# A change to a kernel

A Trainium2 kernel in raw Bass for eight cores. Each change is traced through the code before it is run; then its result is given, and at the end why.

## The inputs

From the reference program:

~~~python
kernel_name = 'mk_prb_d1_jaxref_2048_5a4065'
def setup_inputs(seed: int = 0):
    np.random.seed(seed)
    _w = jnp.asarray
    def _L0_attn_setup():
        import jax, jax.numpy as jnp
        import numpy as np
        NUM_HEADS = 16
        LN_EPS = 1e-05
        def _rope(x):
            S, D = (x.shape[-2], x.shape[-1])
            rot = D // 2
            inv_freq = 1.0 / 10000.0 ** (jnp.arange(0, rot, 2, dtype=jnp.float32) / rot)
            ang = jnp.arange(S, dtype=jnp.float32)[:, None] * inv_freq[None, :]
            ang = jnp.repeat(ang, 2, axis=-1)
            cos, sin = (jnp.cos(ang), jnp.sin(ang))
            xr, xp = (x[..., :rot], x[..., rot:])
            x1, x2 = (xr[..., 0::2], xr[..., 1::2])
            rot_half = jnp.stack((-x2, x1), axis=-1).reshape(xr.shape)
            xr = xr * cos + rot_half * sin
            return jnp.concatenate([xr, xp], axis=-1)
        key = jax.random.key(seed)
        k1, k2, k3 = jax.random.split(key, 3)
        B, S, D = (4, 2048, 2048)
        X = jax.random.normal(k1, (B, S, D), dtype=jnp.float32)
        ln_w = jnp.ones((D,), dtype=jnp.float32)
        ln_b = jnp.zeros((D,), dtype=jnp.float32)
        W_in = jax.random.normal(k2, (D, 3 * D), dtype=jnp.float32) * 0.02
        W_out = jax.random.normal(k3, (D, D), dtype=jnp.float32) * 0.02
        return {'X': X, 'ln_w': ln_w, 'ln_b': ln_b, 'W_in': W_in, 'W_out': W_out}
    _L0_attn_in = _L0_attn_setup()
    def _L0_ffn_setup():
        import jax, jax.numpy as jnp
        import numpy as np
        ZERO_POINT = 128.0
        def _dequant(wq, scale):
            return (wq.astype(jnp.float32) - ZERO_POINT) * scale[:, None]
        key = jax.random.key(seed)
        ks = jax.random.split(key, 7)
        H, I = (2048, 8192)
        B, S = (2, 2048)
        hidden_state = jax.random.normal(ks[0], (B, S, H), dtype=jnp.float32)
        gate_w = jax.random.randint(ks[1], (I, H), 0, 256, dtype=jnp.int32)
        up_w = jax.random.randint(ks[2], (I, H), 0, 256, dtype=jnp.int32)
        down_w = jax.random.randint(ks[3], (H, I), 0, 256, dtype=jnp.int32)
        gate_scale = jax.random.uniform(ks[4], (I,), dtype=jnp.float32) * 0.02
        up_scale = jax.random.uniform(ks[5], (I,), dtype=jnp.float32) * 0.02
        down_scale = jax.random.uniform(ks[6], (H,), dtype=jnp.float32) * 0.02
        return {'hidden_state': hidden_state, 'gate_w': gate_w, 'gate_scale': gate_scale, 'up_w': up_w, 'up_scale': up_scale, 'down_w': down_w, 'down_scale': down_scale}
    _L0_ffn_in = _L0_ffn_setup()
    _d = {
        "L0_attn_X": _L0_attn_in["X"],
        "L0_attn_ln_w": _L0_attn_in["ln_w"],
        "L0_attn_ln_b": _L0_attn_in["ln_b"],
        "L0_attn_W_in": _L0_attn_in["W_in"],
        "L0_attn_W_out": _L0_attn_in["W_out"],
        "L0_ffn_gate_w": _L0_ffn_in["gate_w"],
        "L0_ffn_gate_scale": _L0_ffn_in["gate_scale"],
        "L0_ffn_up_w": _L0_ffn_in["up_w"],
        "L0_ffn_up_scale": _L0_ffn_in["up_scale"],
        "L0_ffn_down_w": _L0_ffn_in["down_w"],
        "L0_ffn_down_scale": _L0_ffn_in["down_scale"],
    }
    _x0 = _d["L0_attn_X"]
    _d["L0_attn_X"] = jax.random.normal(jax.random.fold_in(jax.random.key(seed), 1), (4, 2048, 2048), dtype=_x0.dtype)
    del _x0
    return _d
~~~

## The kernel

This version passes the check below. Parts that the changes do not touch are left out, as marked.

~~~python
import math
from contextlib import ExitStack
import numpy as np
import ml_dtypes
import concourse.bass as bass
import concourse.mybir as mybir
from concourse.bass_utils import run_bass_kernel_spmd
F32 = mybir.dt.float32
BF16 = mybir.dt.bfloat16
F16 = mybir.dt.float16
AF = mybir.ActivationFunctionType
ALU = mybir.AluOpType
# ... lines 13 to 17 left out
NTO = 8
# ... lines 19 to 33 left out
PLACE = [{t: i for i, t in enumerate(ts)} for ts in TILES]
# ... lines 35 to 40 left out
def plan_of(p):
    work = []
    for i, (kind, t) in enumerate(TILES[p]):
# ... lines 44 to 58 left out
LATE = [8, 9] + EARLY + [3, 6] + list(range(10, 32))
# ... lines 60 to 63 left out
class Program:
    def __init__(self, nc, st):
# ... lines 66 to 70 left out
        din("wip", [24, 128, 4096], F32)
        din("wop", [4, 128, 8192], F32)
# ... lines 73 to 89 left out
        def at(name, shape, dtype, offset):
            return nc.alloc_sbuf_tensor_at(name, shape, dtype, offset=offset)
        c = 16512
        self.gsc = at("gsc_sb", [128, NI], F32, c)
        self.usc = at("usc_sb", [128, NI], F32, c + 256)
        self.ones_bb = at("ones_bb", [128, 128], BF16, c + 512)
        self.n128 = at("n128_c", [128, 1], F32, c + 768)
        self.dsc = at("dsc_sb", [128, ND], F32, c + 1792)
        self.rstd = at("rstd_sb", [128, NT], F32, c + 2816)
        self.nmr = at("nmr_sb", [128, NT], F32, c + 2880)
        self.r1p = at("r1p", [128, NT], F32, c + 2944)
        self.eps_c = at("eps_c", [128, 1], F32, c + 3008)
        self.lnw = at("lnw_sb", [128, ND], F32, c + 3072)
        self.lnb = at("lnb_sb", [128, ND], F32, c + 3136)
        self.pm = at("pm_sb", [128, 128], BF16, c + 3200)
        self.idf = at("idf_sb", [128, 128], F32, c + 3456)
        self.ones_f = at("ones_f", [128, 128], F32, c + 3968)
        self.bst = at("bst", [128, 4, 4, 6], F32, c + 4480)
        self.mv = at("mv", [128, NT, 2], F32, c + 4864)
        self.lnv = at("lnv", [128, NT], F32, c + 4992)
        self.rsq = at("rsq", [128, NT], F32, c + 5120)
        self.v1 = at("v1", [128, NT], F32, c + 5184)
        self.ln2 = at("ln2", [128, NT], F32, c + 5248)
        self.r2 = at("r2", [128, NT], F32, c + 5312)
        self.ir2 = at("ir2", [128, NT], F32, c + 5376)
        self.sc = at("sc", [128, NT], F32, c + 5440)
        self.nm = at("nm", [128, NT], F32, c + 5504)
        self.mx = at("mx", [128, 2, 6], F32, c + 5568)
        self.qm = at("qm", [128, 2], F32, c + 5632)
        self.km = at("km", [128, 2], F32, c + 5664)
        self.biasc = [at(f"biasc{i}", [128, 2], F32, c + 5696 + 32 * i) for i in range(2)]
        a = 22272
        self.xn2 = [at(f"xn2_{k}", [128, ND * 512], BF16, a + 16384 * k) for k in range(4)]
        self.cos = at("cos_sb", [128, S], F32, 87808)
        self.sin = at("sin_sb", [128, S], F32, 96000)
        self.k2 = [at(f"k2_{i}", [128, 2 * S], BF16, 104192 + 8192 * i) for i in range(2)]
# ... lines 126 to 132 stand in the diff
        self.rb = at("rb", [128, 512], F32, 206592)
        self.rraw = [at(f"rraw{i}", [128, 512], BF16, 208640 + 1024 * i) for i in range(2)]
        self.ra = [at(f"ra{i}", [128, 512], F32, 210688 + 2048 * i) for i in range(2)]
        self.rs = at("rs", [128, 512], F32, 214784)
        self.sqb = at("sqb", [128, 1024], BF16, 216832)
        self.ctx = [at(f"ctx{i}", [128, 2 * 1024], BF16, 218880 + 4096 * i) for i in range(2)]
        xt_at = [a + 32768, a + 40960, a + 49152, a + 57344, 177920, 186112, 194304, 112384,
                 a + 49152, a + 57344, 177920, 186112, 194304, 112384, 136960, 218880]
        self.xt = [at(f"xt{t}", [128, D], F32, o) for t, o in enumerate(xt_at)]
        self.xnst = [at("xnst0", [128, 8, 512], F16, 136960), at("xnst1", [128, 8, 512], F16, 218880)]
        self.bt = [at(f"bt{i}", [128, 128], F32, 202496 + 512 * i) for i in range(4)]
# ... lines 144 to 151 stand in the diff
        self.wbt = [at(f"wbt{i}", [128, 128], F32, 227072 + 512 * i) for i in range(4)]
        self.raw = [at(f"raw{i}", [128, 4096], F16, o) for i, o in enumerate((55040, 63232, a, a + 8192))]
        self.wsum = [at(f"wsum{i}", [128, 4096], F16, o) for i, o in enumerate((218880, 38656))]
        self.ca = [at(f"ca{i}", [128, 512], F32, 46848 + 2048 * i) for i in range(2)]
        self.cb = [at(f"cb{i}", [128, 512], F32, 50944 + 2048 * i) for i in range(2)]
        self.cc = at("cc", [128, 512], F32, 71424)
        self.hop = at("hop", [128, 7 * 512], BF16, 73472)
        self.h12 = at("h12", [128, 512], BF16, 80640)
        self.xtt = at("xtt", [128, 512], F32, 81664)
        self.hb = [at(f"hb{i}", [128, 7 * 2048], BF16, 153344 + 28672 * i) for i in range(2)]
        self.dw = [at(f"dw{i}", [128, 4096], F16, o) for i, o in enumerate(
            (55040, 63232, a, a + 8192, 38656, 46848, 71424, 79616))]
        self.da = [at(f"da{i}", [128, 512], F32, 210688 + 2048 * i) for i in range(2)]
        self.db = [at(f"db{i}", [128, 512], F32, 214784 + 2048 * i) for i in range(2)]
        self.dd = [at(f"dd{i}", [128, 512], F32, 218880 + 2048 * i) for i in range(2)]
        self.bank = [nc.alloc_psum_tensor(f"bank{i}", [128, 512], F32) for i in range(8)]
        b = self.bank
        self.pj = b[0:2]
        self.pst = b[2:6]
        self.psc = b[2:4]
        self.pcx = b[4:6]
        self.ptu = b[6]
        self.pmi = b[7]
        self.po = b[0:2]
        self.pgu = [b[2:4], b[4:6]]
        self.pdn = [[b[0:2], b[6:8]], [b[2:4], b[4:6]]]
        sem = lambda name: st.enter_context(nc.semaphore(name))
        self.s_const = [sem(f"s_const{i}") for i in range(9)]
        self.s_vconst = sem("s_vconst")
        self.s_ldx = [sem(f"s_ldx{i}") for i in range(16)]
        self.s_bs = sem("s_bs")
        self.s_mv = sem("s_mv")
        self.s_aself = sem("s_aself")
        self.s_vself = sem("s_vself")
        self.s_rs = sem("s_rs")
        self.s_v1 = sem("s_v1")
        self.s_r2 = sem("s_r2")
        self.s_sc = sem("s_sc")
        self.s_xha = sem("s_xha")
        self.s_xhp = sem("s_xhp")
        self.s_bt = sem("s_bt")
        self.s_bT = sem("s_bT")
        self.s_ri = sem("s_ri")
        self.s_tr = sem("s_tr")
# ... lines 196 to 203 stand in the diff
        self.s_ta = sem("s_ta")
        self.s_ts = sem("s_ts")
        self.s_ro = sem("s_ro")
        self.s_sq = sem("s_sq")
        self.s_nm = sem("s_nm")
        self.s_nr = sem("s_nr")
        self.s_bi = sem("s_bi")
        self.s_ms = sem("s_ms")
        self.s_ex = sem("s_ex")
        self.s_av = sem("s_av")
        self.s_sm = sem("s_sm")
        self.s_es = sem("s_es")
        self.s_dn = sem("s_dn")
        self.s_rc = sem("s_rc")
# ... lines 218 to 225 stand in the diff
        self.s_pp = sem("s_pp")
        self.s_poa = sem("s_poa")
        self.s_xl = [sem(f"s_xl{i}") for i in range(4)]
        self.s_r1p = sem("s_r1p")
        self.s_wbt = sem("s_wbt")
        self.s_wT = sem("s_wT")
        self.s_wr = sem("s_wr")
        self.s_xop = sem("s_xop")
        self.s_lr = [sem(f"s_lr{i}") for i in range(4)]
        self.s_gp = {k: sem(f"s_gp{k}") for k in ORDER}
        self.s_gcp = sem("s_gcp")
        self.s_sil = sem("s_sil")
        self.s_fin = sem("s_fin")
        self.s_h12 = sem("s_h12")
        self.s_ws = sem("s_ws")
        self.s_hop = sem("s_hop")
        self.s_hp = sem("s_hp")
        self.s_hst = sem("s_hst")
        self.s_xt = sem("s_xt")
        self.s_xa = sem("s_xa")
        self.s_dl = [sem(f"s_dl{i}") for i in range(8)]
        self.s_hl = [[sem(f"s_hl{i}_{k}") for k in range(7)] for i in range(2)]
        self.s_dc = sem("s_dc")
        self.s_dS = sem("s_dS")
        self.s_dp = {k: sem(f"s_dp{k}") for k in ORDER}
        self.s_dca = sem("s_dca")
        self.s_dcb = sem("s_dcb")
        self.s_dcd = sem("s_dcd")
        self.s_da11 = sem("s_da11")
        self.s_da12 = sem("s_da12")
        self.s_da21 = sem("s_da21")
        self.s_da22 = sem("s_da22")
        self.s_dpa = sem("s_dpa")
        self.s_dpb = sem("s_dpb")
        self.s_dpd = sem("s_dpd")
        self.s_st = sem("s_st")
        self.nv = 0
        self.na = 0
    def tile(self, i):
        return self.acc[:, i * 512:i * 512 + 512]
    def evicted(self, p, tile):
        return 28 * p + PLACE[p][tile] + 1
    def turned(self, p, tile):
        return 6 * p + TURNS[p].index(tile) + 1
    def sync(self, e):
        d = self.d
        self.load_x(e, 0)
        for i, (name, dst) in enumerate([("lnwc", self.lnw), ("lnbc", self.lnb), ("idf", self.idf)]):
# ... lines 274 to 286 stand in the diff
        self.spill_x(e, 0)
        e.wait_ge(self.s_tr, 32)
        for t in (10, 11, 12, 13):
            self.load_x(e, t)
        self.spill_x(e, 1)
        e.wait_ge(self.s_xd[0], 32)
# ... lines 293 to 333 stand in the diff
        e.wait_ge(self.s_po, 32)
        for m in range(2, 4):
            self.load_gu(e, m)
        for j in range(32):
            if j:
                e.wait_ge(self.s_xa, 3 * j)
            e.dma_start(out=self.xtt[:, :], in_=d["xtp"][j // 2, :, j % 2 * 512:j % 2 * 512 + 512]
                        ).then_inc(self.s_xt, 16)
            for m in (2 * j + 4, 2 * j + 5):
                if m < 64:
                    e.wait_ge(self.s_gp[4], m - 3)
                    self.load_gu(e, m)
            if j == 31:
                self.first_down(e)
            e.wait_ge(self.s_hop, 4 * j + 4)
            e.wait_ge(self.s_hp, 3 * j + 3)
            e.dma_start(out=d["hops"][j, :, :, :], in_=self.hop[:, :].rearrange("p (k t) -> p k t", k=7)
                        ).then_inc(self.s_hst, 16)
        e.wait_ge(self.s_gp[4], 64)
        e.wait_ge(self.s_xa, 96)
        for m in range(2, 64):
            if m >= 8:
                e.wait_ge(self.s_dp[4], m - 7)
            if m == 6:
                e.wait_ge(self.s_hst, 16 * 32)
            self.load_dw(e, m)
            part = m % 8 - 2
            if m == 2:
                e.wait_ge(self.s_hst, 16 * 8)
            if m < 8:
                for k in LATER[part]:
                    self.load_h(e, 1, k)
            elif m >= 18 and part >= 0:
                for k in LATER[part]:
                    e.wait_ge(self.s_dp[k], m - part - 10)
                    self.load_h(e, m // 8, k)
        for q in range(8):
            m = 56 + q
            e.wait_ge(self.s_da12, m + 1)
            e.wait_ge(self.s_dpa, m + 1)
            self.store(e, 2 * q)
            e.wait_ge(self.s_da21, m + 1)
            e.wait_ge(self.s_dpd, m + 1)
            self.store(e, 2 * q + 1)
        e.wait_ge(self.s_st, 16 * 16)
    def first_down(self, e):
        for m in range(2):
            self.load_dw(e, m)
        for k in (1, 2, 6, 5):
            e.wait_ge(self.s_gp[k], 64)
        e.wait_ge(self.s_hst, 16 * 4)
        for k in ORDER:
            self.load_h(e, 0, k)
    def load_dw(self, e, m):
        e.dma_start(out=self.dw[m % 8][:, 0:2048], in_=self.d["dwq"][m, :, :]).then_inc(self.s_dl[m % 8], 16)
    def load_h(self, e, r, k):
        e.dma_start(out=self.hb[r % 2][:, XOP[k] * 2048:XOP[k] * 2048 + 2048].rearrange("p (j t) -> p j t", j=4),
                    in_=self.d["hops"][4 * r:4 * r + 4, :, XOP[k], :].rearrange("j p t -> p j t")
                    ).then_inc(self.s_hl[r % 2][XOP[k]], 16)
    def store(self, e, cb):
        e.dma_start(out=self.d["out"][cb * 128:(cb + 1) * 128, :], in_=self.acc[:, cb * 1024:(cb + 1) * 1024]
# ... lines 395 to 407 stand in the diff
            e.dma_start(out=self.d["xns"][:, 8 * q:8 * q + 8, k * 512:(k + 1) * 512], in_=self.xnst[q][:, :, :]
# ... lines 409 to 423 stand in the diff
        self.first_tensor(e)
        self.attn_tensor(e)
        self.out_tensor(e)
        self.ffn_tensor(e)
    def first_tensor(self, e):
        e.wait_ge(self.s_const[2], 16)
        e.wait_ge(self.s_vconst, 4)
        for k in range(4):
            if k < 2:
                e.wait_ge(self.s_bt, 4 * k + 4)
                if k:
                    e.wait_ge(self.s_ri, k)
                for i in range(4):
                    m = e.transpose(self.pmi[:, i * 128:(i + 1) * 128], self.bt[i][:, :], self.idf[:, :])
                m.then_inc(self.s_bT, 1)
            if k == 0:
                e.wait_ge(self.s_xha, 4)
            else:
                e.wait_ge(self.s_xhp, 4 * k)
            for c in range(ND):
                n = 16 * k + c
                if n >= 4:
                    e.wait_ge(self.s_te, n - 3)
                    if n - 4 < 32:
                        e.wait_ge(self.s_tn, n - 3)
                for i in range(4):
                    m = e.transpose(self.pst[n % 4][:, i * 128:(i + 1) * 128],
                                    self.xt[4 * k + i][:, c * 128:(c + 1) * 128], self.idf[:, :])
                m.then_inc(self.s_tr, 1)
            for i, (kind, t) in enumerate(TILES[0]):
# ... lines 454 to 460 stand in the diff
                    self.proj_tensor(e, 0, i, c)
                if kind[1:] == "P":
                    self.turn_tensor(e, 0, TURNS[0].index((kind[0] + "R", t)))
                if kind == "V" and t in (8, 9, 10, 11):
                    for j in (2 * (t - 8), 2 * (t - 8) + 1):
                        self.norm_tensor(e, 0, j)
        for j in range(8, 12):
            self.norm_tensor(e, 0, j)
    def proj_tensor(self, e, p, i, c):
        kind, t = TILES[p][i]
        n = 28 * p + i
        if c == 0 and n >= 2:
            e.wait_ge(self.s_ev, n - 1)
        if kind == "V":
            m = e.matmul(self.pj[n % 2][:, 0:256],
                         self.xn2[t // 4][:, c * 512 + (t % 4) * 128:c * 512 + (t % 4) * 128 + 128],
                         self.wbf[2][:, c * 256:c * 256 + 256], start=(c == 0), stop=(c == ND - 1))
        else:
            half = 128 if kind[1] == "P" else 0
            m = e.matmul(self.pj[n % 2][:, :],
                         self.wbf[0 if kind[0] == "Q" else 1][:, c * 256 + half:c * 256 + half + 128],
                         self.xn2[t][:, c * 512:c * 512 + 512], start=(c == 0), stop=(c == ND - 1))
        if c == ND - 1:
            m.then_inc(self.s_pj, 1)
    def turn_tensor(self, e, p, r):
        n = 6 * p + r
        e.wait_ge(self.s_ev, self.evicted(p, TURNS[p][r]))
        if p == 0 and r == 0:
            e.wait_ge(self.s_const[3], 16)
        if n:
            e.wait_ge(self.s_ts, n)
        if p and r == 0:
# ... lines 493 to 499 left out
                e.wait_ge(self.s_nr, j)
            else:
                e.wait_ge(self.s_ri, 2)
        elif NORM_TURN[j]:
            if j == 4:
                e.wait_ge(self.s_ts, 6 * p + 6)
            else:
                e.wait_ge(self.s_nr, 12 * p + (j if j == 11 else j - 1))
        elif j in (0, 5):
            e.wait_ge(self.s_rc, 4 * (p - 1) + (1 if j == 0 else 2))
        else:
            e.wait_ge(self.s_nr, 12 * p + (j if j < 4 else j - 1))
        e.matmul(self.nbank(p, j)[:, :], self.ones_bb[:, :], self.sqb[:, (j % 2) * 512:(j % 2) * 512 + 512],
                 start=True, stop=True).then_inc(self.s_nm, 1)
    def nbank(self, p, j):
        return self.ptu if p and NORM_TURN[j] else self.pmi
    def attn_tensor(self, e):
        for n in range(64 * 8):
            g, s = n // 64, n % 64
            hh, qg, kb = s // 32, s // 16 % 2, s % 16
            if s == 0:
                e.wait_ge(self.s_ro, 6 * g + 6)
                e.wait_ge(self.s_ev, max(self.evicted(g, ("QP", 1)), self.evicted(g, ("KP", 3))))
            if n >= 2:
                e.wait_ge(self.s_ex, n - 1)
            else:
                e.wait_ge(self.s_te, 64)
            e.matmul(self.psc[n % 2][:, :], self.k2[g % 2][:, hh * 2048 + kb * 128:hh * 2048 + (kb + 1) * 128],
                     self.q2[g % 2][:, hh * 1024 + qg * 512:hh * 1024 + qg * 512 + 512],
                     start=True, stop=True).then_inc(self.s_ms, 1)
            if g < 7:
                p = g + 1
                for what in PLAN[p][s]:
# ... lines 533 to 543 stand in the diff
                    else:
                        self.norm_tensor(e, p, what[1])
            else:
                for k, h in FILL[s]:
                    self.early_tensor(e, k, h)
            if n >= 2:
                self.context_tensor(e, n - 2)
            if kb == DEN_STEP[g] and n >= 16:
                self.den_tensor(e, n // 16 - 1)
        self.context_tensor(e, 510)
        self.context_tensor(e, 511)
    def context_tensor(self, e, m):
        g, u, kb = m // 64, m // 16, m % 16
        hh = m % 64 // 32
        e.wait_ge(self.s_ex, m + 1)
        if m % 64 < 16:
            e.wait_ge(self.s_ev, self.evicted(g, ("V", kb)))
        if kb == 0 and u >= 2:
            e.wait_ge(self.s_cx, u - 1)
        e.matmul(self.pcx[u % 2][:, :], self.v2[g % 2][:, kb * 256 + hh * 128:kb * 256 + (hh + 1) * 128],
                 self.ebig[:, kb * 512:kb * 512 + 512], start=(kb == 0), stop=(kb == 15)).then_inc(self.s_av, 1)
    def den_tensor(self, e, u):
        e.wait_ge(self.s_es, u + 1)
        if u:
            e.wait_ge(self.s_rc, u)
        p = u // 4 + 1
        if u == 0:
            e.wait_ge(self.s_nr, 12)
        elif p < 8 and u % 4 in (1, 2):
            e.wait_ge(self.s_nr, 12 * p + (4 if u % 4 == 1 else 10))
        e.matmul(self.pmi[:, :], self.ones_f[:, :], self.es[u % 2][:, :], start=True, stop=True
                 ).then_inc(self.s_dn, 1)
    def early_tensor(self, e, k, h):
        if h == 0:
# ... lines 578 to 584 stand in the diff
        m = e.matmul(self.po[k % 2][:, :], self.wob[0][:, h * 512 + tb // 2 * 128:h * 512 + tb // 2 * 128 + 128],
                     self.ctxf[:, h * 1024 + tb % 2 * 512:h * 1024 + tb % 2 * 512 + 512],
                     start=(h == 0), stop=(h == 13))
# ... lines 588 to 594 stand in the diff
        self.den_tensor(e, 31)
        e.wait_ge(self.s_pp, 6)
        for h in range(14):
            self.outproj(e, 1, h, 0)
        e.wait_ge(self.s_cx, 32)
        for i in (0, 1):
            for h in (14, 15):
# ... lines 602 to 608 stand in the diff
                e.wait_ge(self.s_poa, i - 3)
            else:
                e.wait_ge(self.s_poe, i - 7)
            if 10 <= i < 14:
                self.row_tensor(e, i - 10)
            first = 14 if i < 8 else 0
            for h in range(first, NH):
                self.outproj(e, i, h, first)
    def outproj(self, e, i, h, first):
        fg, tb = LATE[i] // NTO, LATE[i] % NTO
        m = e.matmul(self.po[i % 2][:, :], self.wob[fg % 2][:, h * 512 + tb // 2 * 128:h * 512 + tb // 2 * 128 + 128],
                     self.ctxf[:, h * 1024 + tb % 2 * 512:h * 1024 + tb % 2 * 512 + 512],
                     start=(h == first), stop=(h == NH - 1))
        if h == NH - 1:
            m.then_inc(self.s_po, 1)
    def row_tensor(self, e, q):
        e.wait_ge(self.s_wbt, 4 * q + 4)
        if q:
            e.wait_ge(self.s_wr, q)
        for i in range(4):
            m = e.transpose(self.ptu[:, i * 128:(i + 1) * 128], self.wbt[i][:, :], self.idf[:, :])
        m.then_inc(self.s_wT, 1)
    def ffn_tensor(self, e):
        for j in range(32):
            for k in ORDER:
                for g in range(2):
                    self.gu_tensor(e, j, k, g)
        for m in range(2):
            self.down_tensor(e, m, 1)
        for m in range(2):
            self.down_tensor(e, m, 2)
        for p in range(32):
            x, y, z, w = range(2 * p, 2 * p + 4)
# ... lines 642 to 814 left out
    def attn_vector(self, e):
# ... lines 816 to 835 left out
        for k in range(len(EARLY)):
            e.wait_ge(self.s_po, k + 3)
# ... lines 838 to 858 left out
    def scale_vector(self, e, u):
# ... lines 860 to 866 left out
        if g < 7:
            if g >= 2:
                e.wait_ge(self.s_cd[h % 2], 16 * (g - 1))
# ... lines 870 to 911 left out
            self.inner_vector(e, j)
            if j < 31:
                self.wsum_vector(e, j + 1, 3, 1)
            self.hop_vector(e, j, 0)
            self.final_vector(e, j, 2, 0)
            self.final_vector(e, j, 2, 1)
            self.hop_vector(e, j, 1)
        self.dsum_vector(e, 0)
        self.dsum_vector(e, 1)
        self.down_vector(e, 0, 11)
        self.down_vector(e, 1, 11)
        self.dsum_vector(e, 2)
        self.dsum_vector(e, 3)
        for p in range(32):
            x, y = 2 * p, 2 * p + 1
            self.down_vector(e, x, 22)
            self.down_vector(e, y, 22)
            if p < 30:
                self.dsum_vector(e, x + 4)
                self.dsum_vector(e, y + 4)
            self.down_vector(e, x, 12)
            self.down_vector(e, y, 12)
            if p < 31:
                self.down_vector(e, x + 2, 11)
                self.down_vector(e, y + 2, 11)
            self.down_vector(e, x, 21)
            self.down_vector(e, y, 21)
    def wsum_vector(self, e, j, k, g):
        m, w, s = 2 * j + g, self.raw[(2 * j + g) % 4], self.wsum[g]
        n = 8 * j + {5: 1 + 2 * g, 6: 2 + 2 * g, 7: 5 + g, 3: 7 + g}[k]
        if j:
            e.wait_ge(self.s_gp[k], m - 1)
# ... lines 944 to 950 stand in the diff
        if k == 6:
            e.wait_ge(self.s_ws, n - 1)
            e.tensor_sub(s[:, 1024:2048], s[:, 0:1024], w[:, 0:1024]).then_inc(self.s_ws, 1)
        if k == 7:
            e.tensor_sub(s[:, 2048:3072], w[:, 0:1024], w[:, 2048:3072]).then_inc(self.s_ws, 1)
        if k == 3:
            e.wait_ge(self.s_ws, 8 * j + 2 + 2 * g)
            e.tensor_sub(s[:, 3072:4096], w[:, 1024:2048], s[:, 1024:2048]).then_inc(self.s_ws, 1)
    def final_vector(self, e, j, which, g):
        k = (2, 7, 4)[which]
        e.wait_ge(self.s_gp[k], 2 * j + 1 + g)
        e.wait_ge(self.s_gcp, 6 * j + (1, 5, 3)[which] + g)
        dst, src = (self.cb if which == 2 else self.ca)[g], self.pgu[g][1]
        if g:
            u = self.usc[:, 2 * j + (which > 0):2 * j + (which > 0) + 1]
            e.scalar_tensor_tensor(dst[:, :], src[:, :], u, dst[:, :], ALU.mult, ALU.add).then_inc(self.s_fin, 1)
        else:
            e.tensor_add(dst[:, :], src[:, :], dst[:, :]).then_inc(self.s_fin, 1)
    def inner_vector(self, e, j):
        e.wait_ge(self.s_gp[3], 2 * j + 2)
        e.wait_ge(self.s_sil, 4 * j + 3)
        e.scalar_tensor_tensor(self.h12[:, :], self.pgu[1][0][:, :], self.usc[:, 2 * j:2 * j + 1], self.cc[:, :],
                               ALU.mult, ALU.mult).then_inc(self.s_h12, 1)
    def hop_vector(self, e, j, part):
        def h(k):
            return self.hop[:, XOP[k] * 512:XOP[k] * 512 + 512]
        if part == 0:
            e.wait_ge(self.s_h12, j + 1)
            e.wait_ge(self.s_hp, 3 * j + 2)
            if j:
                e.wait_ge(self.s_hst, 16 * j)
            e.tensor_sub(h(5), self.h12[:, :], h(1)).then_inc(self.s_hop, 1)
# ... lines 983 to 1025 left out
    def first_scalar(self, e):
# ... lines 1027 to 1034 left out
        for k in range(4):
# ... lines 1036 to 1045 left out
            for i, (kind, t) in enumerate(TILES[0]):
# ... lines 1047 to 1122 left out
    def out_scalar(self, e):
        for i in [0, 1] + list(range(8, 32)):
            e.wait_ge(self.s_po, i + 1)
# ... lines 1126 to 1161 left out
    def copy_scalar(self, e, j, which, g):
# ... lines 1163 to 1169 left out
        if j == 0 and which == 0 and g == 0:
            e.wait_ge(self.s_po, 32)
        dst, src = (self.cb if which == 1 else self.ca)[g], self.pgu[g][0]
        if g:
            e.activation(dst[:, :], src[:, :], AF.Copy,
                         scale=self.usc[:, 2 * j + (which > 0):2 * j + (which > 0) + 1]).then_inc(self.s_gcp, 1)
        else:
            e.activation(dst[:, :], src[:, :], AF.Copy).then_inc(self.s_gcp, 1)
    def silu_scalar(self, e, j, which):
        n = 2 * j + which % 2
        if which == 2:
            e.wait_ge(self.s_gp[3], 2 * j + 1)
            if j:
                e.wait_ge(self.s_h12, j)
            e.activation(self.cc[:, :], self.pgu[0][0][:, :], AF.Silu, scale=self.gsc[:, n:n + 1]
                         ).then_inc(self.s_sil, 1)
            return
        e.wait_ge(self.s_fin, 6 * j + {0: 1, 1: 3, 3: 5}[which])
        t = self.cb[0] if which == 3 else self.ca[0]
        e.activation(t[:, :], t[:, :], AF.Silu, scale=self.gsc[:, n:n + 1]).then_inc(self.s_sil, 1)
    def centre_scalar(self, e, m):
        w = self.dw[m % 8][:, 0:2048]
        e.wait_ge(self.s_dl[m % 8], 16 * (m // 8 + 1))
        e.activation(w, w, AF.Identity, bias=self.n128[:, :]).then_inc(self.s_dc, 1)
    def down_scalar(self, e, m, what):
        k, dst, done, freed = {"a": (1, self.da, self.s_dca, self.s_dpa), "b": (6, self.db, self.s_dcb, self.s_dpb),
                               "d": (5, self.dd, self.s_dcd, self.s_dpd)}[what]
        cb = 2 * (m % 8) + (what != "a")
        e.wait_ge(self.s_dp[k], m + 1)
        if m >= 2:
            e.wait_ge(freed, m - 1)
        elif m == 0 and what == "a":
            e.wait_ge(self.s_xa, 96)
# ... lines 1203 to 1241 stand in the diff
        for j in range(32):
            self.inner_pool(e, j, 0)
            self.x_pool(e, j)
            self.inner_pool(e, j, 1)
            self.inner_pool(e, j, 2)
        for m in range(2):
            self.down_pool(e, m, "a")
        for p in range(32):
            x, y = 2 * p, 2 * p + 1
            for what in "bd":
                self.down_pool(e, x, what)
                self.down_pool(e, y, what)
            if p < 31:
                self.down_pool(e, x + 2, "a")
                self.down_pool(e, y + 2, "a")
    def inner_pool(self, e, j, which):
        if j and which == 0:
            e.wait_ge(self.s_hst, 16 * j)
        e.wait_ge(self.s_fin, 6 * j + 2 * which + 2)
        e.wait_ge(self.s_sil, 4 * j + (1, 2, 4)[which])
        k = (1, 3, 2)[which]
        t = self.cb if which == 2 else self.ca
        e.tensor_mul(self.hop[:, XOP[k] * 512:XOP[k] * 512 + 512], t[1][:, :], t[0][:, :]).then_inc(self.s_hp, 1)
    def x_pool(self, e, j):
        th = j % 2 * 512
        e.wait_ge(self.s_xt, 16 * j + 16)
        e.tensor_mul(self.xtt[:, :], self.xtt[:, :], self.rrow[0][:, th:th + 512]).then_inc(self.s_xa, 1)
        e.wait_ge(self.s_xa, 3 * j + 1)
        e.tensor_add(self.xtt[:, :], self.xtt[:, :], self.rrow[1][:, th:th + 512]).then_inc(self.s_xa, 1)
        e.wait_ge(self.s_xa, 3 * j + 2)
        e.tensor_add(self.tile(j), self.tile(j), self.xtt[:, :]).then_inc(self.s_xa, 1)
    def down_pool(self, e, m, what):
        cb, th = 2 * (m % 8) + (what != "a"), what == "d"
        src, ready, done = {"a": (self.da, self.s_dca, self.s_dpa), "b": (self.db, self.s_dcb, self.s_dpb),
                            "d": (self.dd, self.s_dcd, self.s_dpd)}[what]
        e.wait_ge(ready, m + 1)
        if what == "a":
            e.wait_ge(self.s_da11, m + 1)
        if what == "b" and m >= 8:
            e.wait_ge(self.s_da21, m - 7)
        if what == "d":
# ... lines 1283 to 1301 stand in the diff
            e.tensor_scalar(self.xt[t][:, :], self.xt[t][:, :], self.sc[:, t:t + 1], self.nm[:, t:t + 1],
                            ALU.mult, ALU.add).then_inc(self.s_xhp, 1)
    def turn_pool(self, e, p, r):
        kind, t = TURNS[p][r]
        n = 6 * p + r
        e.wait_ge(self.s_ev, self.evicted(p, (kind, t)))
        if n == 0:
            e.wait_ge(self.s_const[4], 16)
        if n >= 2:
            e.wait_ge(self.s_ro, n - 1)
        e.tensor_mul(self.ra[n % 2][:, :], self.rraw[n % 2][:, :], self.cos[:, t * 512:(t + 1) * 512]
                     ).then_inc(self.s_ta, 1)
def build_program():
    nc = bass.Bass("TRN2", target_bir_lowering=False)
    with ExitStack() as st:
        p = Program(nc, st)
        with nc.Block() as blk:
            blk.sync(p.sync)
            blk.tensor(p.tensor)
            blk.vector(p.vector)
            blk.scalar(p.scalar)
            blk.gpsimd(p.gpsimd)
    return nc
def host_prep(inputs):
    X = np.asarray(inputs["L0_attn_X"], dtype=np.float32)
    ln_w = np.asarray(inputs["L0_attn_ln_w"], dtype=np.float32)
    ln_b = np.asarray(inputs["L0_attn_ln_b"], dtype=np.float32)
    W_in = np.ascontiguousarray(np.asarray(inputs["L0_attn_W_in"], dtype=np.float32))
    W_out = np.asarray(inputs["L0_attn_W_out"], dtype=np.float32)
    gw = np.asarray(inputs["L0_ffn_gate_w"])
    uw = np.asarray(inputs["L0_ffn_up_w"])
    dw = np.asarray(inputs["L0_ffn_down_w"])
# ... lines 1334 to 1336 left out
    wip = np.empty((24, 128, 4096), np.float32)
    turned = np.concatenate([np.arange(0, 64), np.arange(128, 192), np.arange(192, 256), np.arange(64, 128)])
    for g in range(8):
        for w, base in enumerate((0, 2048, 4096)):
# ... lines 1341 to 1343 left out
            wip[g * 3 + w] = blk.reshape(16, 128, 256).transpose(1, 0, 2).reshape(128, 4096)
    wop = np.empty((4, 128, 8192), np.float32)
    for fg in range(4):
        blk = W_out[:, fg * 512:(fg + 1) * 512]
        wop[fg] = blk.reshape(16, 128, 512).transpose(1, 0, 2).reshape(128, 8192)
# ... lines 1349 to 1357 left out
    shared = dict(
        wip=wip, wop=wop, guq=guq, dwq=dwq,
# ... lines 1360 to 1398 left out
~~~

## The check

Each version is built for the chip and then run in the instruction-level simulator with its race detector on. The run must end, and the outputs must be finite and agree with the reference within bounds. A version can fail by a data race, a semaphore race, a deadlock, NaN or inf, wrong values, a read of memory that it has not written, or a refusal by the build. The simulator fills memory that was never written with NaN and refuses most reads of bytes that still belong to an earlier tile. The race detector takes semaphore waits and drains, with what follows from them, as order. Queue order serves between TensorE's matmuls and transposes, except in the row-tile case below; on another engine it does not order a compute instruction's write after an earlier compute instruction's read, whatever the distance. It also counts as data races, when nothing orders them, two engines on one PSUM bank and 32-partition quadrant, reads included; two matmuls from different row tiles of one tiling mode into one bank and quadrant; and two Pool instructions in which different Q7 cores both read or both write the same 16 partitions, the cores being counted from each operand's start partition. A wait on an engine's compute instruction covers its earlier compute instructions. Most reads of SBUF or PSUM bytes last written under another tensor's name are refused, padding included.

## Change 1, to the kernel above

~~~diff
--- before.py
+++ after.py
@@ -126,7 +126,6 @@
         self.q2 = [at(f"q2_{i}", [128, 2 * 1024], BF16, 120576 + 4096 * i) for i in range(2)]
         self.v2 = [at(f"v2_{i}", [128, NT * 256], BF16, 128768 + 8192 * i) for i in range(2)]
         self.wbf = [at(f"wbf{i}", [128, 4096], BF16, 145152 + 8192 * i) for i in range(3)]
-        self.wf32 = [at(f"wf32_{i}", [128, 512], F32, 169728 + 2048 * i) for i in range(4)]
         self.ebig = at("ebig", [128, 16 * 512], BF16, 177920)
         self.tsum = at("tsum", [128, 2048], F32, 194304)
         self.es = [at(f"es{i}", [128, 512], F32, 202496 + 2048 * i) for i in range(2)]
@@ -144,8 +143,6 @@
         self.ri = at("ri", [128, 512], F32, 206592)
         self.ctxf = at("ctxf", [128, NH * 1024], BF16, a)
         self.wob = [at(f"wob{i}", [128, 8192], BF16, a + 32768 + 16384 * i) for i in range(2)]
-        self.wof = [[at(f"wof{w}{i}", [128, 512], F32, o + 2048 * i) for i in range(4)]
-                    for w, o in enumerate((208640, 218880))]
         self.acc = at("out_acc", [128, NTO * D], F32, 87808)
         self.xop = [at(f"xop{i}", [128, 4096], F16, 153344 + 8192 * i) for i in range(7)]
         self.rrow = [at(f"rrow{i}", [128, 1024], F32, 210688 + 4096 * i) for i in range(2)]
@@ -196,8 +193,7 @@
         self.s_te = sem("s_te")
         self.s_tn = sem("s_tn")
         self.s_xd = [sem(f"s_xd{i}") for i in range(2)]
-        self.s_wl = [sem(f"s_wl{i}") for i in range(4)]
-        self.s_wc = sem("s_wc")
+        self.s_wd = [sem(f"s_wd{i}") for i in range(3)]
         self.s_pj = sem("s_pj")
         self.s_ev = sem("s_ev")
         self.s_tu = sem("s_tu")
@@ -218,8 +214,7 @@
         self.s_cx = sem("s_cx")
         self.s_cd = [sem(f"s_cd{i}") for i in range(2)]
         self.s_cl = sem("s_cl")
-        self.s_wol = [sem(f"s_wol{i}") for i in range(4)]
-        self.s_woc = sem("s_woc")
+        self.s_wod = [sem(f"s_wod{i}") for i in range(4)]
         self.s_po = sem("s_po")
         self.s_poe = sem("s_poe")
         self.s_pf = sem("s_pf")
@@ -274,13 +269,10 @@
             e.dma_start(out=dst[:, :], in_=d[name][:, :]).then_inc(self.s_const[i], 16)
         for t in (1, 2, 3):
             self.load_x(e, t)
-        self.load_w(e, 0)
         for i, (name, dst) in enumerate([("pmat", self.pm), ("cosp", self.cos), ("sinp", self.sin)]):
             e.dma_start(out=dst[:, :], in_=d[name][:, :]).then_inc(self.s_const[3 + i], 16)
-        self.load_w(e, 1)
         for t in (4, 5, 6, 7):
             self.load_x(e, t)
-        self.load_w(e, 2)
         e.wait_ge(self.s_tr, 16)
         for t in (8, 9):
             self.load_x(e, t)
@@ -293,41 +285,24 @@
         self.load_x(e, 14)
         e.wait_ge(self.s_xd[1], 32)
         self.load_x(e, 15)
-        self.load_w(e, 3)
-        self.load_w(e, 4)
         for i, (name, dst) in enumerate([("gscp", self.gsc), ("uscp", self.usc), ("dscp", self.dsc)]):
             e.dma_start(out=dst[:, :], in_=d[name][:, :]).then_inc(self.s_const[6 + i], 16)
-        for g in range(7):
-            self.load_w(e, 3 * (g + 1) + 2)
-            if g:
-                self.spill_ctx(e, 2 * g - 1)
-            if g < 6:
-                self.load_w(e, 3 * (g + 2))
-            self.spill_ctx(e, 2 * g)
-            if g < 6:
-                self.load_w(e, 3 * (g + 2) + 1)
+        for h in range(13):
+            self.spill_ctx(e, h)
         e.wait_ge(self.s_ro, 6 * 8)
         e.wait_ge(self.s_pj, 28 * 8)
-        for n in range(8):
-            self.load_wo(e, n)
         for q in range(2):
             e.wait_ge(self.s_cd[q], 16 * 6)
         for h in range(12):
             self.load_ctx(e, h)
         self.spill_ctx(e, 13)
-        for n in range(8, 16):
-            self.load_wo(e, n)
         for q in range(2):
             e.wait_ge(self.s_cd[q], 16 * 7)
             self.load_ctx(e, 12 + q)
-        for n in range(16, 32):
-            self.load_wo(e, n)
         e.wait_ge(self.s_cx, 32)
         for i, (slot, half, th) in enumerate(((0, 0, 0), (6, 0, 1), (1, 1, 0), (5, 1, 1))):
             e.dma_start(out=self.xop[slot][:, :].rearrange("p (c t) -> p c t", c=8),
                         in_=d["xns"][:, 8 * half:8 * half + 8, 512 * th:512 * th + 512]).then_inc(self.s_xl[i], 16)
-        for n in range(32, 64):
-            self.load_wo(e, n)
         e.wait_ge(self.s_po, 24)
         for m in range(2):
             self.load_gu(e, m)
@@ -395,13 +370,6 @@
                     ).then_inc(self.s_st, 16)
     def load_x(self, e, t):
         e.dma_start(out=self.xt[t][:, :], in_=self.d["xb"][t * 128:(t + 1) * 128, :]).then_inc(self.s_ldx[t], 16)
-    def load_w(self, e, j):
-        for q in range(8):
-            n = 8 * j + q
-            if n >= 4:
-                e.wait_ge(self.s_wc, n - 3)
-            e.dma_start(out=self.wf32[n % 4][:, :], in_=self.d["wip"][j, :, q * 512:(q + 1) * 512]
-                        ).then_inc(self.s_wl[n % 4], 16)
     def spill_x(self, e, k):
         for q in range(2):
             e.wait_ge(self.s_tn, 16 * k + 8 * q + 8)
@@ -409,15 +377,12 @@
                         ).then_inc(self.s_xd[q], 16)
     def spill_ctx(self, e, h):
         e.wait_ge(self.s_cx, 2 * h + 2)
+        if h >= 2:
+            e.wait_ge(self.s_cd[h % 2], 16 * (h // 2))
         e.dma_start(out=self.d["ctxs"][h, :, :], in_=self.ctx[h // 2 % 2][:, (h % 2) * 1024:(h % 2 + 1) * 1024]
                     ).then_inc(self.s_cd[h % 2], 16)
     def load_ctx(self, e, h):
         e.dma_start(out=self.ctxf[:, h * 1024:(h + 1) * 1024], in_=self.d["ctxs"][h, :, :]).then_inc(self.s_cl, 16)
-    def load_wo(self, e, n):
-        if n >= 4:
-            e.wait_ge(self.s_woc, n - 3)
-        e.dma_start(out=self.wof[n >= 16][n % 4][:, :], in_=self.d["wop"][n // 16, :, (n % 16) * 512:(n % 16 + 1) * 512]
-                    ).then_inc(self.s_wol[n % 4], 16)
     def load_gu(self, e, m):
         e.dma_start(out=self.raw[m % 4][:, :], in_=self.d["guq"][m, :, :]).then_inc(self.s_lr[m % 4], 16)
     def tensor(self, e):
@@ -454,7 +419,7 @@
                 if (t // 4 if kind == "V" else t) != k:
                     continue
                 if i in (0, 2, 4):
-                    e.wait_ge(self.s_wc, 4 * i + 8)
+                    e.wait_ge(self.s_wd[i // 2], 32)
                 if i == 0 or (kind, t) in (("QR", 1), ("KR", 2), ("KR", 3)):
                     e.wait_ge(self.s_te, 16 * k + 16)
                 for c in range(ND):
@@ -533,11 +498,11 @@
                     if what[0] == "mm":
                         i, c = what[1:]
                         if c == 0 and TILES[p][i] == ("QR", 0):
-                            e.wait_ge(self.s_wc, 24 * p + 8)
+                            e.wait_ge(self.s_wd[0], 32 * (p + 1))
                         if c == 0 and TILES[p][i] == ("KR", 0):
-                            e.wait_ge(self.s_wc, 24 * p + 16)
+                            e.wait_ge(self.s_wd[1], 32 * (p + 1))
                         if c == 0 and TILES[p][i] == ("V", 0):
-                            e.wait_ge(self.s_wc, 24 * p + 24)
+                            e.wait_ge(self.s_wd[2], 32 * (p + 1))
                         self.proj_tensor(e, p, i, c)
                     elif what[0] == "turn":
                         self.turn_tensor(e, p, what[1])
@@ -578,7 +543,7 @@
             if k == 0:
                 e.wait_ge(self.s_ev, 28 * 8)
                 e.wait_ge(self.s_cl, 16 * 14)
-                e.wait_ge(self.s_woc, 16)
+                e.wait_ge(self.s_wod[0], 64)
             if k >= 2:
                 e.wait_ge(self.s_pp, k - 1)
         tb = EARLY[k]
@@ -588,7 +553,7 @@
         if h == 13:
             m.then_inc(self.s_pf, 1)
     def out_tensor(self, e):
-        e.wait_ge(self.s_woc, 32)
+        e.wait_ge(self.s_wod[1], 64)
         e.wait_ge(self.s_pp, 5)
         for h in range(14):
             self.outproj(e, 0, h, 0)
@@ -602,7 +567,7 @@
                 self.outproj(e, i, h, 0)
         for i in range(2, 32):
             if i in (16, 24):
-                e.wait_ge(self.s_woc, 2 * i + 16)
+                e.wait_ge(self.s_wod[2 if i == 16 else 3], 64)
             if i < 4:
                 e.wait_ge(self.s_poe, i - 1)
             elif i < 10:
@@ -944,7 +909,7 @@
         elif g and k == 5:
             e.wait_ge(self.s_po, 32)
         elif k == 5:
-            e.wait_ge(self.s_woc, 64)
+            e.wait_ge(self.s_wod[3], 64)
         if k == 5:
             e.wait_ge(self.s_lr[m % 4], 16 * (m // 4 + 1))
             e.tensor_add(s[:, 0:1024], w[:, 2048:3072], w[:, 3072:4096]).then_inc(self.s_ws, 1)
@@ -1203,39 +1168,36 @@
         e.activation(dst[m % 2][:, :], self.pdn[m // 2 % 2][m % 2][0][:, :], AF.Copy,
                      scale=self.dsc[:, cb:cb + 1]).then_inc(done, 1)
     def gpsimd(self, e):
-        self.cast_pool(e, 0)
-        self.cast_pool(e, 1)
+        for j in range(3):
+            self.load_w(e, j)
         self.turn_pool(e, 0, 0)
         self.rows_pool(e, 1)
-        self.cast_pool(e, 2)
         self.turn_pool(e, 0, 1)
         self.turn_pool(e, 0, 2)
         self.turn_pool(e, 0, 3)
         self.rows_pool(e, 2)
-        self.cast_pool(e, 3)
         self.turn_pool(e, 0, 4)
         self.rows_pool(e, 3)
         self.turn_pool(e, 0, 5)
-        self.cast_pool(e, 4)
+        self.load_w(e, 3)
+        self.load_w(e, 4)
         for g in range(7):
             p = g + 1
             for s in range(64):
                 for what in PLAN[p][s]:
                     if what[0] == "turn":
                         self.turn_pool(e, p, what[1])
-                if s < 16 and s % 2:
-                    self.cast_part(e, 3 * p + 2, s // 2)
-                if p < 7 and 16 <= s < 32 and s % 2:
-                    self.cast_part(e, 3 * p + 3, (s - 16) // 2)
-                if p < 7 and 40 <= s < 56 and s % 2:
-                    self.cast_part(e, 3 * p + 4, (s - 40) // 2)
+                if s == 1:
+                    self.load_w(e, 3 * p + 2)
+                if p < 7 and s == 17:
+                    self.load_w(e, 3 * p + 3)
+                if p < 7 and s == 41:
+                    self.load_w(e, 3 * p + 4)
         e.wait_ge(self.s_pj, 28 * 8)
-        for n in range(32):
-            self.cast_out(e, n)
-        for n in range(32, 64):
-            if n % 16 == 0:
-                e.wait_ge(self.s_po, 10 if n == 32 else 16)
-            self.cast_out(e, n)
+        for fg in range(4):
+            if fg >= 2:
+                e.wait_ge(self.s_po, 10 if fg == 2 else 16)
+            self.load_wo(e, fg)
         e.wait_ge(self.s_poe, 26)
         e.wait_ge(self.s_poa, 6)
         e.wait_ge(self.s_wr, 4)
@@ -1283,19 +1245,17 @@
             e.wait_ge(self.s_da22, m + 1)
         a = self.tile(2 * cb + th)
         e.tensor_add(a, a, src[m % 2][:, :]).then_inc(done, 1)
-    def cast_out(self, e, n):
-        e.wait_ge(self.s_wol[n % 4], 16 * (n // 4 + 1))
-        e.tensor_copy(self.wob[n // 16 % 2][:, (n % 16) * 512:(n % 16 + 1) * 512], self.wof[n >= 16][n % 4][:, :]
-                      ).then_inc(self.s_woc, 1)
-    def cast_pool(self, e, j):
-        for q in range(8):
-            self.cast_part(e, j, q)
-    def cast_part(self, e, j, q):
-        p, w, n = j // 3, j % 3, 8 * j + q
-        e.wait_ge(self.s_wl[n % 4], 16 * (n // 4 + 1))
-        if q == 0 and p:
+    def load_wo(self, e, fg):
+        for q in range(4):
+            e.dma_start(out=self.wob[fg % 2][:, q * 2048:q * 2048 + 2048],
+                        in_=self.d["wop"][fg, :, q * 2048:q * 2048 + 2048]).then_inc(self.s_wod[fg], 16)
+    def load_w(self, e, j):
+        p, w = j // 3, j % 3
+        if p:
             e.wait_ge(self.s_pj, self.evicted(p - 1, (("QP", 1), ("KP", 3), ("V", 15))[w]))
-        e.tensor_copy(self.wbf[w][:, q * 512:(q + 1) * 512], self.wf32[n % 4][:, :]).then_inc(self.s_wc, 1)
+        for q in range(2):
+            e.dma_start(out=self.wbf[w][:, q * 2048:q * 2048 + 2048],
+                        in_=self.d["wip"][j, :, q * 2048:q * 2048 + 2048]).then_inc(self.s_wd[w], 16)
     def rows_pool(self, e, k):
         e.wait_ge(self.s_sc, 4 + k)
         for t in range(4 * k, 4 * k + 4):
~~~

### Trace

1. The diff, hunk by hunk.
- `wf32` (169728, 8 KiB) and `wof` (208640 and 218880) are removed.
- Semaphores `s_wl`, `s_wc`, `s_wol`, `s_woc` (10) give way to `s_wd[3]` and `s_wod[4]` (7).
- sync: every `load_w` and `load_wo` is gone; the context spills become `for h in range(13)`.
- `spill_ctx` gains a wait on `s_cd[h % 2]`.
- tensor: `s_wc` waits become `s_wd[w]` at 32 or 32*(p+1); `s_woc` waits become `s_wod[fg]` at 64.
- vector: `wsum_vector` waits `s_wod[3]` at 64.
- gpsimd: casts become `load_w` (two DMAs into `wbf[w]`) and `load_wo` (four DMAs into `wob[fg % 2]`).

2. Is a DMA from F32 DRAM into BF16 SBUF legal? `load_w` copies `wip[j, :, q*2048:+2048]` (F32) to `wbf[w][:, q*2048:+2048]` (BF16), both [128, 2048]. The Trainium skill's page on DMA allows a cast only on DMAs issued from GpSimd. `load_w` and `load_wo` are now called only from `gpsimd`, so the operands are legal. Two pieces cover 4096 columns and four cover 8192.

3. Do the first loads arrive before use? j=0,1,2 give p=0 and w=0,1,2 with no wait, each adding 2*16=32 to its own semaphore. In `first_tensor`, i=0,2,4 waits `s_wd[0]`, `s_wd[1]`, `s_wd[2]` at 32. The old counts were 8, 16, 24, the ends of casts 0, 1, 2, so the mapping is the same. `wbf` occupies 145152..169728; `xt14` and `xnst0` end at 145152 and `ebig` starts at 177920. Nothing else is live in those bytes then.

4. Can a reload overwrite weights still being read? j=3 is p=1, w=0: Pool waits `s_pj` at `evicted(0, ("QP", 1))`, the same condition the old q=0 cast had. That increment rides on the last matmul of the tile, and TensorE matmuls finish in order. j=26 (p=8) never occurs: `p < 7` bounds 3p+3 and 3p+4, and at p=7 only j=23 is loaded. j=5 comes at p=1, s=1; j=6 at p=1, s=17; j=7 at s=41. All 24 groups appear once.

5. Could a `s_wd` wait be met by the wrong increments? For w=0, p=1 the wait is 64. The p=1 DMAs are issued after an `s_pj` value reached only after TensorE passed its wait for 32, since that wait precedes the matmuls on the queue. The p=2 loads likewise follow the wait for 64. Last: p=7 waits 256 = 8*32. The page on DMA warns that two DMAs sharing a semaphore can fill an intermediate count early; here every wait asks for the full total of everything issued, so the warning does not bite.

6. Does Pool's new order deadlock? Loads 3 and 4 now sit after `turn_pool(e, 0, 5)`. The turns of pass 0 depend on pass 0 tiles, whose weights are j=0..2. The loads wait on pass 0 projections. In the loop the new calls stand at s=1, 17, 41, exactly where each old q=0 cast made the same `s_pj` wait. No cycle appears.

7. The output weights. `load_wo(0)` writes `wob[0]` at 55040..71424 and `load_wo(1)` writes 71424..87808, formerly `xn2_2` and `xn2_3`. Both follow `s_pj` at 224, the last projection read. Block 2 reuses `wob[0]` after `s_po` 10: i=0..9 covers LATE tiles 8, 9, EARLY, 3, 6, so block 0 is finished, and the early partial matmuls are earlier on TensorE. Block 3 reuses `wob[1]` after `s_po` 16, when tiles 10..15 are finished. Waits: block 0 in `early_tensor`, block 1 at `out_tensor`, block 2 at i=16, block 3 at i=24; each is 64 = 4*16 on a semaphore used once.

8. Do the spills lose an order with the removed loads? Old heads were 0, then 1, 2, up to 11, 12; new is 0..12 in order, then 13 later. For h=2 the new wait is `s_cd[0]` 16, spill 0's total; for h=12 it is 96, for h=13 96 on `s_cd[1]`. Each semaphore thus has one DMA in flight. Vector waits 16*(g-1) before reusing `ctx`; at g=6 that is 80, reached by pairs 0..4, and pair 5 is issued only after sync saw 80. The later wait 16*6 was already satisfied before spill 12. Vector waits on pair g-2 and sync on an older spill, so no loop forms.

9. Removed waits also covered earlier Pool work: `s_wc` was incremented by a Pool instruction. Is some order lost? `turn_pool` reads `rraw` and `cos` and writes `ra`, with its own `s_ta`, `s_ro` and `s_ev`. `rows_pool` results are awaited through `s_xhp`. sync reloads `xt` after `s_tr`, which follows `s_xhp`. The consumer lines of `s_ta` are left out; the printed `s_ro` pacing of the next turns stands. `acc` at 87808 over `cos` is reached only after TensorE passed `s_ro` 48 at g=7.

10. Does xop slot 6 (202496..210688) lose its guard? sync still waits `s_ro` 48, `s_pj` 224 and `s_cx` 32 before that DMA; they cover `rraw` and `es`, the latter through den, reciprocal and the final context scaling. Slots 0 and 1 overlay `wbf`, all of whose DMAs were awaited by TensorE before those projections.

11. `wsum[0]` at 218880 overlays `ctx`. Vector waits `s_wod[3]` 64, so Pool passed `s_po` 16, so TensorE passed `s_cl` 16*14, so sync saw `s_cd` 16*7 on both. All fourteen spills are finished. The `wof` bytes no longer exist as a hazard.

12. `raw[0]`, `raw[1]` overlay `wob[0]` after `s_po` 24: tiles i=16..23 used block 2 and are finished, and TensorE had awaited its DMA. `xtt` and `load_gu` 2, 3 come after `s_po` 32. This holds.

13. Left-out lines could name a removed semaphore, but no printed line does, and the printed count of 24*8 and 64 casts was all Pool's. The riskiest new access is the `wbf[w]` reload under the preceding pass's matmuls, closed by `e.wait_ge(self.s_pj, self.evicted(p - 1, ...))`. No fault was found; the forecast is that the run finishes with matching values.

Verdict before the run: it passes the check (chance of passing: 88 in 100).

### Result

The version passed the check. It also gave the right result on a Trainium2 chip.

## Why change 1 passed

A near version failed with a semaphore race:

~~~text
SemaphoreRace: DVE (I-15903) waits for semaphore $165 s_cd0 >= 16, which can be met by SP (I-211) (incremented it to 16) and also by SP (I-215) (incremented it to 32): on hardware the wait may pass after either.
~~~

From that version to this one:

~~~diff
--- before.py
+++ after.py
@@ -378,4 +378,6 @@
     def spill_ctx(self, e, h):
         e.wait_ge(self.s_cx, 2 * h + 2)
+        if h >= 2:
+            e.wait_ge(self.s_cd[h % 2], 16 * (h // 2))
         e.dma_start(out=self.d["ctxs"][h, :, :], in_=self.ctx[h // 2 % 2][:, (h % 2) * 1024:(h % 2 + 1) * 1024]
                     ).then_inc(self.s_cd[h % 2], 16)
~~~

The change most easily breaks in the context spills. Heads 0, 2, 4 and on all add 16 to `s_cd[0]`, the odd heads to `s_cd[1]`, and the vector engine waits `16 * (g - 1)` there from g = 2. Once the `load_w` calls, with their `s_wc` waits, leave the sync queue, `for h in range(13)` runs the spills back to back, held only by `s_cx`, which says that a head is computed, not that the preceding spill on its semaphore has landed.

The near version lacks only the added wait. Its message names a DVE wait for `s_cd0 >= 16` that one SP increment to 16 and another to 32 can both meet. These are the spills of heads 0 and 2, the first two that add to that semaphore. The message gives the checker's rule. The DMA page agrees: with two DMAs in flight on one semaphore, the later one's engine increments can fill the earlier one's count.

`e.wait_ge(self.s_cd[h % 2], 16 * (h // 2))` keeps it right: spill 2 is issued after `s_cd[0]` reached 16, spill 12 after 96, so one spill per semaphore is in flight. No cycle forms, since the vector engine needs the spill two groups back.

The old kernel had the same bare `spill_ctx`. `load_w` calls stood between its spills; no run shows which edge gave the order.

The trace in hindsight. Step 8 decided it: one spill in flight per `s_cd` semaphore.

Step 8 is also partly false: "The later wait 16*6 was already satisfied before spill 12" is true of `s_cd[0]` only. On `s_cd[1]` sync had seen 80, before head 11, and the later wait for 96 is where spill 11 is awaited.

Step 9 is partly false: "sync reloads `xt` after `s_tr`, which follows `s_xhp`". The reload after `s_tr` 16 follows `s_xha` 4, since k = 0 takes that branch.

Step 9 rested on left-out consumers of `s_ta`, and step 13 on left-out lines not naming a removed semaphore. The pass settles both for this build. Step 13 called the `wbf[w]` reload the riskiest access; the near run points to the spills.

To carry over. When a change removes waits that stood between DMAs sharing a semaphore, check that each next DMA is issued only after the earlier one's full count, or after the wait itself, wherever another engine waits for an intermediate total.
